# A change to a kernel

A Trainium2 kernel in raw Bass for eight cores. Each change is traced through the code before it is run; then its result is given, and at the end why.

## The inputs

From the reference program:

~~~python
kernel_name = 'mk_seq_postln_d1_jaxref_1024_255f34'
def setup_inputs(seed: int = 0):
    np.random.seed(seed)
    _w = jnp.asarray
    def _L0_attn_setup():
        import jax, jax.numpy as jnp
        import numpy as np
        D_MODEL = 1024
        N_HEADS = 16
        D_HEAD = D_MODEL // N_HEADS
        BLOCK = 128
        B, T = (2, 2048)
        def _flash_attention(Q, K, V, block_size, scale):
            Bb, H, Tt, d = Q.shape
            n_blocks = Tt // block_size
            Kb = K.reshape(Bb, H, n_blocks, block_size, d).transpose(2, 0, 1, 3, 4)
            Vb = V.reshape(Bb, H, n_blocks, block_size, d).transpose(2, 0, 1, 3, 4)
            starts = jnp.arange(n_blocks) * block_size
            q_pos = jnp.arange(Tt)
            def step(carry, xs):
                m, l, acc = carry
                kb, vb, st = xs
                scores = scale * jnp.einsum('bhtd,bhsd->bhts', Q, kb)
                kv_pos = st + jnp.arange(block_size)
                future = kv_pos[None, :] > q_pos[:, None]
                scores = jnp.where(future[None, None], -jnp.inf, scores)
                m_new = jnp.maximum(m, jnp.max(scores, axis=-1, keepdims=True))
                p = jnp.exp(scores - m_new)
                corr = jnp.exp(m - m_new)
                l = corr * l + jnp.sum(p, axis=-1, keepdims=True)
                acc = corr * acc + jnp.einsum('bhts,bhsd->bhtd', p, vb)
                return ((m_new, l, acc), None)
            m0 = jnp.full((Bb, H, Tt, 1), -jnp.inf, dtype=jnp.float32)
            l0 = jnp.zeros((Bb, H, Tt, 1), dtype=jnp.float32)
            a0 = jnp.zeros((Bb, H, Tt, d), dtype=jnp.float32)
            (m, l, acc), _ = jax.lax.scan(step, (m0, l0, a0), (Kb, Vb, starts))
            return acc / jnp.maximum(l, 1e-12)
        key = jax.random.key(seed)
        ks = jax.random.split(key, 5)
        x = jax.random.normal(ks[0], (B, T, D_MODEL), dtype=jnp.float32)
        def init_w(k):
            return jax.random.normal(k, (D_MODEL, D_MODEL), dtype=jnp.float32) / np.sqrt(D_MODEL).astype(np.float32)
        return {'x': x, 'Wq': init_w(ks[1]), 'Wk': init_w(ks[2]), 'Wv': init_w(ks[3]), 'Wo': init_w(ks[4])}
    _L0_attn_in = _L0_attn_setup()
    def _L0_ffn_setup():
        import jax, jax.numpy as jnp
        import numpy as np
        DIM = 1024
        HIDDEN = 3072
        SCALE = 1.0 / 127.0
        def _dequant(w_int, dtype):
            return w_int.astype(dtype) * jnp.asarray(SCALE, dtype)
        key = jax.random.key(seed)
        k_x, k_g, k_u, k_d = jax.random.split(key, 4)
        x = jax.random.normal(k_x, (4, 2048, DIM), dtype=jnp.float32)
        w_gate = jax.random.randint(k_g, (HIDDEN, DIM), -127, 128, dtype=jnp.int32)
        w_up = jax.random.randint(k_u, (HIDDEN, DIM), -127, 128, dtype=jnp.int32)
        w_down = jax.random.randint(k_d, (DIM, HIDDEN), -127, 128, dtype=jnp.int32)
        return {'x': x, 'w_gate': w_gate, 'w_up': w_up, 'w_down': w_down}
    _L0_ffn_in = _L0_ffn_setup()
    _d = {
        "L0_attn_x": _L0_attn_in["x"],
        "L0_attn_Wq": _L0_attn_in["Wq"],
        "L0_attn_Wk": _L0_attn_in["Wk"],
        "L0_attn_Wv": _L0_attn_in["Wv"],
        "L0_attn_Wo": _L0_attn_in["Wo"],
        "L0_ffn_w_gate": _L0_ffn_in["w_gate"],
        "L0_ffn_w_up": _L0_ffn_in["w_up"],
        "L0_ffn_w_down": _L0_ffn_in["w_down"],
    }
    _x0 = _d["L0_attn_x"]
    _d["L0_attn_x"] = jax.random.normal(jax.random.fold_in(jax.random.key(seed), 1), (4, 4096, 1024), dtype=_x0.dtype)
    del _x0
    return _d
~~~

## The kernel

This version passes the check below.

~~~python
import numpy as np
import ml_dtypes
from contextlib import ExitStack
import concourse.bass as bass
import concourse.mybir as mybir
from concourse.bass_utils import run_bass_kernel_spmd
F32 = mybir.dt.float32
BF16 = mybir.dt.bfloat16
I32 = mybir.dt.int32
AF = mybir.ActivationFunctionType
AX = mybir.AxisListType
ALU = mybir.AluOpType
SBUF_BASE = 16512
FULL_CFG = dict(D=1024, NH=16, DH=64, HID=3072, T=4096, B=4,
                SCALE=0.125, QSCALE=1.0 / 127.0, EPS=1e-5)
def _own_blocks(cfg, parity):
    return [2 * j + parity for j in range(cfg["T"] // 256)]
def _key_blocks(cfg, parity):
    out = []
    for g in range(cfg["T"] // 1024):
        out += [8 * g + 2 * j + parity for j in range(4)]
        out += [8 * g + 2 * j + 1 - parity for j in range(4)]
    return out
def preload_table_set(nc, set_name):
    from concourse.hw_specs import get_activation_tables
    names = list(get_activation_tables(nc.m.arch))
    idx = names.index(set_name)
    return nc.scalar.add_instruction(mybir.InstLoadActFuncSet(
        name=nc.get_next_instruction_name(), act_func_set_id=idx, ins=[], outs=[]))
class Sem:
    def __init__(self, stack, nc, name):
        self.h = stack.enter_context(nc.semaphore(name))
        self.n = 0
    def inc(self, instr, k=1):
        instr.then_inc(self.h, k)
        self.n += k
        return self.n
def wait(engine, sem, value):
    if value > 0:
        engine.wait_ge(sem.h, value)
def bank_steps(g):
    steps = []
    for kb in range(8 * g):
        steps.append(([(kb, 0, 512, 0)], None))
    own, oth = 8 * g, 8 * g + 4
    for base, m in ((own, 0), (oth, 1)):
        steps.append(([(base, 0, 512, 0)], (m, 1)))
    for base, m in ((own, 0), (oth, 1)):
        steps.append(([(base + 1, 128, 384, 0), (base + 3, 384, 128, 384)], (m, 384)))
    steps.append(([(own + 2, 256, 256, 0), (oth + 2, 256, 256, 256)], (2, 256)))
    return steps
def build_program(cfg):
    D, NH, HID, T = cfg["D"], cfg["NH"], cfg["HID"], cfg["T"]
    NCH = D // 128
    NHC = HID // 128
    TOWN = T // 2
    NTS = T // 512
    NBANK = TOWN // 512
    NPASS = NH // 2
    NTT = TOWN // 128
    NWB = 4
    NPT = 6
    NOS = 3
    QS = cfg["QSCALE"]
    VW = 4 * 65
    EPS = float(cfg["EPS"])
    nc = bass.Bass("TRN2", target_bir_lowering=False, num_devices=1)
    pe, dve, act, pool, sp_q = nc.tensor, nc.vector, nc.scalar, nc.gpsimd, nc.sync
    xP = nc.dram_tensor("xP", [NTS, 128, NCH * 512], F32, kind="ExternalInput").ap()
    xtok = nc.dram_tensor("xtok", [TOWN, D], F32, kind="ExternalInput").ap()
    wqP = nc.dram_tensor("wqP", [NPASS, 128, NCH * 128], F32, kind="ExternalInput").ap()
    wkP = nc.dram_tensor("wkP", [NPASS, 128, NCH * 128], F32, kind="ExternalInput").ap()
    wvP = nc.dram_tensor("wvP", [NPASS // 2, 128, NCH * 256], F32, kind="ExternalInput").ap()
    woP = nc.dram_tensor("woP", [128, NCH * D], F32, kind="ExternalInput").ap()
    wguP = nc.dram_tensor("wguP", [NHC, 128, 2 * D], I32, kind="ExternalInput").ap()
    wdP = nc.dram_tensor("wdP", [128, NHC * D], I32, kind="ExternalInput").ap()
    maskd = nc.dram_tensor("maskd", [128, 3 * 512], BF16, kind="ExternalInput").ap()
    identd = nc.dram_tensor("identd", [128, 128], BF16, kind="ExternalInput").ap()
    selfd = nc.dram_tensor("selfd", [128, 4], F32, kind="ExternalInput").ap()
    yout = nc.dram_tensor("yout", [TOWN, D], F32, kind="ExternalOutput").ap()
    linvd = nc.dram_tensor("linvd", [NPASS * NBANK, 1024], F32, kind="Internal").ap()
    wgub = nc.dram_tensor("wgub", [NHC, 128, 2 * D], BF16, kind="Internal").ap()
    wdb = nc.dram_tensor("wdb", [128, NHC * D], BF16, kind="Internal").ap()
    KB = 1024
    st = ExitStack()
    with st:
        def region(offset):
            at = [SBUF_BASE + offset]
            def place(name, shape, dtype):
                size = {F32: 4, BF16: 2}[dtype]
                for n in shape[1:]:
                    size *= n
                t = nc.alloc_sbuf_tensor_at(name, shape, dtype, offset=at[0])
                at[0] += (size + 31) // 32 * 32
                return t
            return place
        A0, B0, C0 = 0, 64 * KB, 112 * KB
        D0 = C0 + 58 * KB
        F0 = D0 + 28 * KB
        at_a = region(A0)
        xb = [at_a(f"xb{i}", [128, NCH * 512], BF16) for i in range(NTS)]
        at_a = region(A0)
        x1 = [at_a(f"x1_{t}", [128, D], F32) for t in range(NTT)]
        at_b = region(B0)
        ofm = at_b("ofm", [128, NCH * TOWN], BF16)
        wkq = [at_b(f"wkq{i}", [128, NCH * 128], BF16) for i in range(4)]
        wkb, wqb = [wkq[2], wkq[0]], [wkq[3], wkq[1]]
        wvb = [at_b(f"wvb{i}", [128, NCH * 256], BF16) for i in range(2)]
        at_b = region(B0 + 32 * KB)
        wob = at_b("wob", [128, NCH * D], BF16)
        at_b = region(B0)
        wd = at_b("wd", [128, NHC * D], BF16)
        at_c = region(C0)
        kbuf = [at_c(f"kbuf{i}", [128, T], BF16) for i in range(2)]
        qbuf = [at_c(f"qbuf{i}", [128, TOWN], BF16) for i in range(2)]
        vbuf = [at_c(f"vbuf{i}", [128, 32 * VW], BF16) for i in range(2)]
        at_c = region(C0)
        x1T = [at_c(f"x1T{i}", [128, NCH * 512], BF16) for i in range(4)]
        wgu = [at_c(f"wgu{i}", [128, 2 * D], BF16) for i in range(NWB)]
        ybf = [at_c(f"ybf{i}", [128, D], BF16) for i in range(3)]
        sgb = [at_c(f"sgb{i}", [128, 512], BF16) for i in range(2)]
        at_d = region(D0)
        pt = [at_d(f"pt{i}", [128, 1024], BF16) for i in range(NPT)]
        ostg = [at_d(f"ostg{i}", [65, 1024], F32) for i in range(NOS)]
        lb = [at_d("lb0", [64, 1024], F32)]
        at_d = region(D0)
        hbuf = at_d("hbuf", [128, NHC * 512], BF16)
        at_f = region(F0)
        sq = at_f("sq", [128, 2048], BF16)
        mk = at_f("mk", [128, 3 * 512], BF16)
        ident = at_f("ident", [128, 128], BF16)
        onesb = at_f("onesb", [128, 32], BF16)
        onesf = at_f("onesf", [128, 128], F32)
        self4 = at_f("self4", [128, 4], F32)
        epsc = at_f("epsc", [128, 1], F32)
        cbias = [at_f(f"cbias{i}", [128, 1], F32) for i in range(2)]
        red = at_f("red", [128, 4], F32)
        e8 = at_f("e8", [128, 8], F32)
        kq = at_f("kq", [128, 4], F32)
        lcol = [at_f(f"lcol{i}", [128, 8], F32) for i in range(4)]
        rcol = [at_f(f"rcol{i}", [128, 8], F32) for i in range(4)]
        st6 = [at_f(f"st6_{i}", [128, 12], F32) for i in range(2)]
        mv = [at_f(f"mv{t}", [128, 8], F32) for t in range(NTT)]
        s_pe = Sem(st, nc, "s_pe")
        s_dve = Sem(st, nc, "s_dve")
        s_act = Sem(st, nc, "s_act")
        s_ini = Sem(st, nc, "s_ini")
        s_xb = [Sem(st, nc, f"s_xb{i}") for i in range(NTS)]
        s_wk = [Sem(st, nc, f"s_wk{i}") for i in range(2)]
        s_wq = [Sem(st, nc, f"s_wq{i}") for i in range(2)]
        s_wv = [Sem(st, nc, f"s_wv{i}") for i in range(2)]
        s_lc = [Sem(st, nc, f"s_lc{i}") for i in range(4)]
        s_lw = [Sem(st, nc, f"s_lw{i}") for i in range(4)]
        s_lb = [Sem(st, nc, "s_lb0")]
        s_wo = Sem(st, nc, "s_wo")
        s_x1 = [Sem(st, nc, f"s_x1{i}") for i in range(4)]
        s_wg = [Sem(st, nc, f"s_wg{i}") for i in range(NWB)]
        s_wd = [Sem(st, nc, f"s_wd{i}") for i in range(6)]
        s_out = Sem(st, nc, "s_out")
        s_cv = Sem(st, nc, "s_cv")
        s_ini.inc(sp_q.dma_start(mk[:, :], maskd), 16)
        s_ini.inc(sp_q.dma_start(ident[:, :], identd), 16)
        s_ini.inc(sp_q.dma_start(self4[:, :], selfd), 16)
        dve.memset(onesb[:, :], 1.0)
        dve.memset(onesf[:, :], 1.0)
        dve.memset(epsc[:, :], EPS)
        for i in range(2):
            ones_at = vbuf[i][:, :].rearrange("p (k c) -> p k c", c=65)[:, :, 64:65]
            s_dve.inc(dve.memset(ones_at, 1.0))
        preset = s_dve.n
        preload_table_set(nc, "natural_log_exp_and_others")
        wk_at, wq_at, wv_at = {}, {}, {}
        def load_wk(p):
            wk_at[p] = s_wk[p % 2].inc(pool.dma_start(wkb[p % 2][:, :], wkP[p]), 16)
        def load_wq(p):
            wq_at[p] = s_wq[p % 2].inc(pool.dma_start(wqb[p % 2][:, :], wqP[p]), 16)
        def load_wv(v):
            wv_at[v] = s_wv[v % 2].inc(pool.dma_start(wvb[v % 2][:, :], wvP[v]), 16)
        def load_x(ts):
            s_xb[ts].inc(pool.dma_start(xb[ts][:, :], xP[ts]), 16)
        load_wk(0)
        load_x(0)
        load_wq(0)
        load_wv(0)
        for ts in range(1, NTS):
            load_x(ts)
        load_wk(1)
        load_wq(1)
        load_wv(1)
        att_ps = ExitStack()
        sps = [att_ps.enter_context(nc.psum_tensor(f"sps{i}", [128, 1024], F32))
               for i in range(2)]
        ops = att_ps.enter_context(nc.psum_tensor("ops", [65, 1024], F32))
        pp = [att_ps.enter_context(nc.psum_tensor(f"pp{i}", [128, 512], F32))
              for i in range(2)]
        pp_free = [0, 0]
        pp_turn = [0]
        def next_pp():
            i = pp_turn[0] % 2
            pp_turn[0] += 1
            return i
        k_ready, q_ready, v_ready, c_ready = {}, {}, {}, {}
        def k_group(p, ts):
            i = next_pp()
            wait(pe, s_dve, pp_free[i])
            wait(pe, s_wk[p % 2], wk_at[p])
            wait(pe, s_xb[ts], 16)
            for c in range(NCH):
                mm = pe.matmul(pp[i][:, :], wkb[p % 2][:, c * 128:(c + 1) * 128],
                               xb[ts][:, c * 512:(c + 1) * 512],
                               start=(c == 0), stop=(c == NCH - 1))
                if c < NCH - 1:
                    yield 1.0
            s_pe.inc(mm)
            wait(dve, s_pe, s_pe.n)
            s_dve.inc(dve.tensor_copy(kbuf[p % 2][:, ts * 512:(ts + 1) * 512], pp[i][:, :]))
            pp_free[i] = s_dve.n
            k_ready[p] = s_dve.n
            yield 1.0
        def q_group(p, g):
            i = next_pp()
            wait(pe, s_dve, pp_free[i])
            wait(pe, s_wq[p % 2], wq_at[p])
            wait(pe, s_xb[2 * g], 16)
            for c in range(NCH):
                mm = pe.matmul(pp[i][:, :], wqb[p % 2][:, c * 128:(c + 1) * 128],
                               xb[2 * g][:, c * 512:(c + 1) * 512],
                               start=(c == 0), stop=(c == NCH - 1))
                if c < NCH - 1:
                    yield 1.0
            s_pe.inc(mm)
            wait(dve, s_pe, s_pe.n)
            s_dve.inc(dve.tensor_scalar_mul(qbuf[p % 2][:, g * 512:(g + 1) * 512],
                                            pp[i][:, :], cfg["SCALE"]))
            pp_free[i] = s_dve.n
            q_ready[p] = s_dve.n
            yield 1.0
        def v_group(v, ts, half):
            i = next_pp()
            wait(pe, s_dve, pp_free[i])
            wait(pe, s_wv[v % 2], wv_at[v])
            wait(pe, s_xb[ts], 16)
            for b in range(2):
                t0 = (2 * half + b) * 128
                for c in range(NCH):
                    mm = pe.matmul(pp[i][:, b * 256:(b + 1) * 256],
                                   xb[ts][:, c * 512 + t0:c * 512 + t0 + 128],
                                   wvb[v % 2][:, c * 256:(c + 1) * 256],
                                   start=(c == 0), stop=(c == NCH - 1))
                    if b == 0 or c < NCH - 1:
                        yield 0.52
            s_pe.inc(mm)
            wait(dve, s_pe, s_pe.n)
            kb = ts * 4 + half * 2
            dst = vbuf[v % 2][:, kb * VW:(kb + 2) * VW].rearrange(
                "p (k c) -> p k c", c=65)[:, :, 0:64]
            src = pp[i][:, :].rearrange("p (k c) -> p k c", c=64)
            s_dve.inc(dve.tensor_copy(dst, src))
            pp_free[i] = s_dve.n
            v_ready[v] = s_dve.n
            yield 0.52
        sq_free = [0]
        sq_at = [0, 0]
        nrm_at = [0, 0, 0]
        act_c = [0]
        e8_free = [0]
        def squares(p, part):
            src = (kbuf[p % 2][:, 0:2048], kbuf[p % 2][:, 2048:4096], qbuf[p % 2][:, :])[part]
            wait(dve, s_dve, max(k_ready[p], q_ready.get(p, 0)))
            wait(dve, s_pe, sq_free[0])
            for h in range(2):
                s_dve.inc(dve.tensor_mul(sq[:, h * 1024:(h + 1) * 1024],
                                         src[:, h * 1024:(h + 1) * 1024],
                                         src[:, h * 1024:(h + 1) * 1024]))
            sq_at[0] = s_dve.n
        def norms(p, part):
            i = next_pp()
            wait(pe, s_dve, max(pp_free[i], sq_at[0], preset))
            for j in range(4):
                mm = pe.matmul(pp[i][32 * j:32 * j + 32, :], onesb[:, :],
                               sq[:, j * 512:(j + 1) * 512], start=True, stop=True)
            s_pe.inc(mm)
            sq_free[0] = s_pe.n
            wait(dve, s_pe, s_pe.n)
            s_dve.inc(dve.reduce_max(red[:, part:part + 1], pp[i][:, :], axis=AX.X))
            pp_free[i] = s_dve.n
            nrm_at[part] = s_dve.n
        def spread(p):
            wait(dve, s_ini, s_ini.n)
            wait(dve, s_dve, s_dve.n)
            wait(dve, s_pe, e8_free[0])
            s_dve.inc(dve.tensor_max(red[:, 0:1], red[:, 0:1], red[:, 1:2]))
            wait(dve, s_dve, s_dve.n)
            dve.tensor_scalar_mul(e8[:, 0:4], self4[:, :], red[:, 0:1])
            s_dve.inc(dve.tensor_scalar_mul(e8[:, 4:8], self4[:, :], red[:, 2:3]))
            sq_at[1] = s_dve.n
        def gather_max(p):
            i = next_pp()
            wait(pe, s_dve, max(pp_free[i], sq_at[1]))
            e8_free[0] = s_pe.inc(pe.matmul(pp[i][:, 0:8], onesf[:, :], e8[:, :],
                                            start=True, stop=True))
            wait(dve, s_pe, s_pe.n)
            wait(dve, s_act, act_c[0])
            s_dve.inc(dve.reduce_max(kq[:, 0:2], pp[i][:, 0:8].rearrange(
                "p (a b) -> p a b", a=2), axis=AX.X))
            pp_free[i] = s_dve.n
            sq_at[1] = s_dve.n
        def roots(p):
            wait(act, s_dve, sq_at[1])
            s_act.inc(act.activation(kq[:, 2:4], kq[:, 0:2], AF.Ln))
            wait(act, s_act, s_act.n)
            act_c[0] = s_act.inc(act.activation(kq[:, 0:2], kq[:, 2:4], AF.Exp, scale=0.5))
            wait(dve, s_act, s_act.n)
            c_ready[p] = s_dve.inc(dve.scalar_tensor_tensor(
                cbias[p % 2][:, 0:1], kq[:, 0:1], -1.0, kq[:, 1:2],
                op0=ALU.mult, op1=ALU.mult))
        def bound(p):
            squares(p, 0)
            yield 0.5
            norms(p, 0)
            squares(p, 1)
            yield 1.5
            norms(p, 1)
            squares(p, 2)
            yield 1.5
            norms(p, 2)
            spread(p)
            yield 1.5
            gather_max(p)
            yield 0.5
            roots(p)
            yield 0.0
        ALONE = 4.0
        def together(groups, stages):
            for g in groups:
                yield from g
                cost = next(stages, None)
                if cost is not None:
                    yield cost
            for cost in stages:
                yield cost + ALONE
        pending = []
        tick = [0]
        pieces = [(wgub[n], wguP[n]) for n in range(NHC)]
        pieces += [(wdb[:, n * 2 * D:(n + 1) * 2 * D], wdP[:, n * 2 * D:(n + 1) * 2 * D])
                   for n in range(NHC // 2)]
        def convert_piece():
            if pieces:
                to, of = pieces.pop(0)
                wait(pool, s_pe, s_pe.n)
                s_cv.inc(pool.dma_start(to, of), 16)
        def wo_load(n):
            s_wo.inc(pool.dma_start(wob[:, n * D:(n + 1) * D], woP[:, n * D:(n + 1) * D]), 16)
        def x1_load(t, x_done):
            wait(pool, s_pe, x_done)
            s_x1[t // 4].inc(pool.dma_start(x1[t][:, :], xtok[t * 128:(t + 1) * 128, :]), 16)
        def proj_kq(p):
            for ts in range(NTS):
                yield from k_group(p, ts)
                if ts % 2 == 1:
                    yield from q_group(p, ts // 2)
                    if p == NPASS - 1:
                        for k in range(4):
                            pending.append((tick[0] + 1 + 3 * k,
                                            lambda t=2 * ts - 2 + k, n=s_pe.n: x1_load(t, n)))
                        pending.sort(key=lambda e: e[0])
            if p + 2 < NPASS:
                wait(pool, s_pe, s_pe.n)
                load_wk(p + 2)
                load_wq(p + 2)
        def filler(p):
            if p + 1 >= NPASS:
                return
            v = (p + 2) // 2
            yield from proj_kq(p + 1)
            groups = []
            if 2 * v < NPASS:
                lo = 0 if p % 2 == 0 else NTS // 2
                groups = [v_group(v, ts, h) for ts in range(lo, lo + NTS // 2) for h in range(2)]
            yield from together(groups, bound(p + 1))
            if p % 2 == 1 and v + 1 < NPASS // 2:
                wait(pool, s_pe, s_pe.n)
                load_wv(v + 1)
        def filler_cost(p):
            if p + 1 >= NPASS:
                return 0.0
            cost = 12 * 8 + 5.5
            if p == NPASS - 2:
                cost += 6 * ALONE
            if 2 * ((p + 2) // 2) < NPASS:
                cost += 8 * 16 * 0.52
            return cost
        for ts in range(NTS):
            for _ in k_group(0, ts):
                pass
            if ts % 2 == 0:
                for _ in q_group(0, ts // 2):
                    pass
            if ts < NTS - 1:
                for h in range(2):
                    for _ in v_group(0, ts, h):
                        pass
            if ts == NTS // 2:
                squares(0, 0)
            if ts == NTS // 2 + 1:
                norms(0, 0)
        wait(pool, s_pe, s_pe.n)
        load_wk(2)
        load_wq(2)
        work = filler(0)
        rate = [filler_cost(0) / 68.0]
        credit = [0.0]
        def fill(least):
            if credit[0] < least:
                return
            while credit[0] > 0:
                cost = next(work, None)
                if cost is None:
                    credit[0] = 0.0
                    return
                credit[0] -= cost
        def ahead(units):
            for _ in range(units):
                next(work)
        squares(0, 1)
        for _ in v_group(0, NTS - 1, 0):
            pass
        norms(0, 1)
        squares(0, 2)
        for _ in v_group(0, NTS - 1, 1):
            pass
        norms(0, 2)
        spread(0)
        ahead(8)
        gather_max(0)
        ahead(4)
        roots(0)
        plan = []
        for p in range(NPASS):
            for g in range(NBANK):
                bs = bank_steps(g)
                for n, (segs, mask) in enumerate(bs):
                    plan.append(dict(p=p, g=g, unit=p * NBANK + g, segs=segs, mask=mask,
                                     first=(n == 0), last=(n == len(bs) - 1),
                                     opens=(g == 0 and n == 0)))
        exp_at = {}
        pt_at = {}
        pv_at = {}
        evac_at = [0]
        wo_ready = {}
        def scores(j):
            s = plan[j]
            p, g = s["p"], s["g"]
            buf = sps[j % 2]
            kt, qt = kbuf[p % 2], qbuf[p % 2]
            if j >= 2:
                wait(pe, s_act, exp_at[j - 2])
            if s["opens"]:
                wait(pe, s_dve, max(k_ready[p], q_ready[p]))
            for kb, q0, w, so in s["segs"]:
                for h in range(2):
                    r = slice(64 * h, 64 * h + 64)
                    mm = pe.matmul(buf[:, h * 512 + so:h * 512 + so + w],
                                   kt[r, kb * 128:kb * 128 + 128],
                                   qt[r, g * 512 + q0:g * 512 + q0 + w],
                                   start=True, stop=True)
            s_pe.inc(mm)
            wait(act, s_pe, s_pe.n)
            if s["opens"]:
                wait(act, s_dve, c_ready[p])
            exp_at[j] = s_act.inc(act.activation(pt[j % NPT][:, :], buf[:, :], AF.Exp,
                                                 bias=cbias[p % 2][:, 0:1]))
            pt_at[j] = (s_act, s_act.n)
        def masks(j):
            s = plan[j]
            if s["mask"] is None:
                return
            kind, stride = s["mask"]
            wait(dve, s_act, exp_at[j])
            if j == 0:
                wait(dve, s_ini, s_ini.n)
            t = pt[j % NPT][:, :]
            m = mk[:, kind * 512:(kind + 1) * 512]
            if stride == 1:
                tv = t.rearrange("p (h q) -> p h q", h=2)[:, :, 0:128]
                mv_ = m[:, 0:256].rearrange("p (h q) -> p h q", h=2)
            else:
                tv = t.rearrange("p (h b q) -> p h b q", h=2, q=128)[:, :, 0:4:stride // 128, :]
                mv_ = m.rearrange("p (h b q) -> p h b q", h=2, q=128)
            s_dve.inc(dve.tensor_mul(tv, tv, mv_))
            pt_at[j] = (s_dve, s_dve.n)
        def values(j, half_turn, turn_of_heads):
            s = plan[j]
            p = s["p"]
            vt = vbuf[(p // 2) % 2]
            if half_turn == 0:
                wait(pe, pt_at[j][0], pt_at[j][1])
                if s["first"]:
                    wait(pe, s_dve, evac_at[0])
                if s["opens"]:
                    wait(pe, s_dve, v_ready[p // 2])
            for kb, q0, w, so in s["segs"]:
                for half in range(2):
                    h = half ^ turn_of_heads
                    r = slice(64 * half, 64 * half + 64)
                    c0 = kb * VW + (2 * (p % 2) + h) * 65
                    mm = pe.matmul(ops[:, h * 512 + q0:h * 512 + q0 + w],
                                   vt[r, c0:c0 + 65],
                                   pt[j % NPT][r, h * 512 + so:h * 512 + so + w],
                                   start=(s["first"] and half_turn == 0),
                                   stop=(s["last"] and half_turn == 1),
                                   skip_group_check=True)
            pv_at[j] = s_pe.inc(mm)
        ostg_free = [0] * NOS
        lb_free = [0]
        def unit_out(u, j):
            o = ostg[u % NOS]
            wait(dve, s_pe, pv_at[j])
            wait(dve, s_dve, ostg_free[u % NOS])
            evac_at[0] = s_dve.inc(dve.tensor_copy(o[:, :], ops[:, :]))
            i = u % 4
            wait(sp_q, s_dve, s_dve.n)
            s_lc[i].inc(sp_q.dma_start(lcol[i][:, :], o[64:65, :]), 16)
        def unit_recip(u):
            i = u % 4
            wait(dve, s_lc[i], s_lc[i].n)
            wait(dve, s_lw[i], s_lw[i].n)
            s_dve.inc(dve.reciprocal(rcol[i][:, :], lcol[i][:, :]))
            wait(sp_q, s_dve, s_dve.n)
            s_lw[i].inc(sp_q.dma_start(
                linvd[u:u + 1, :].rearrange("o (p f) -> (o p) f", f=8), rcol[i][:, :]), 16)
            wait(sp_q, s_lw[i], s_lw[i].n)
            k = 0
            wait(sp_q, s_dve, lb_free[k])
            s_lb[k].inc(sp_q.dma_start(
                lb[k][:, :], linvd[u:u + 1, :].partition_broadcast(64)), 16)
        def unit_scale(u):
            k = 0
            p, g = u // NBANK, u % NBANK
            o = ostg[u % NOS]
            wait(dve, s_lb[k], s_lb[k].n)
            for h in range(2):
                s_dve.inc(dve.tensor_mul(
                    ofm[64 * h:64 * h + 64, p * TOWN + g * 512:p * TOWN + g * 512 + 512],
                    o[0:64, h * 512:(h + 1) * 512], lb[k][:, h * 512:(h + 1) * 512]))
            ostg_free[u % NOS] = s_dve.n
            lb_free[k] = s_dve.n
            wo_ready[u] = s_dve.n
        def settle(now):
            while pending and pending[0][0] <= now:
                pending.pop(0)[1]()
        def look_ahead(j):
            nonlocal work
            if j >= NJ:
                return
            s = plan[j]
            if s["opens"] and j > 0:
                for _ in work:
                    pass
                p = s["p"]
                work = filler(p)
                rate[0] = filler_cost(p) / 67.0
                credit[0] = 0.0
            scores(j)
        def finished(j):
            done = plan[j]
            if done["last"]:
                u = done["unit"]
                unit_out(u, j)
                late = (6, 13) if done["g"] == NBANK - 1 else (8, 18)
                pending.append((tick[0] + late[0], lambda u=u: unit_recip(u)))
                pending.append((tick[0] + late[1], lambda u=u: unit_scale(u)))
                pending.sort(key=lambda e: e[0])
            if done["p"] < NPASS - 1 and j % 13 == 12:
                convert_piece()
            n = j - (NJ - 136)
            if 0 <= n < 48 and n % 8 == 2:
                wait(pool, s_pe, s_pe.n)
                wo_load(2 + n // 8)
            if n in (68, 70):
                wait(pool, s_pe, s_pe.n)
                wo_load((n - 68) // 2)
        NJ = len(plan)
        periods = []
        for j in range(NJ):
            if periods and len(periods[-1]) == 1 and plan[periods[-1][0]]["unit"] == plan[j]["unit"]:
                periods[-1].append(j)
            else:
                periods.append([j])
        periods += [[], []]
        AT_END = 7.5
        scores(0)
        scores(1)
        begun, fresh = [], []
        for n, now in enumerate(periods):
            heads = n % 2
            tick[0] = now[0] if now else NJ
            if begun:
                wait(pe, s_pe, pv_at[begun[-1]])
            for j in begun:
                values(j, 1, heads)
                finished(j)
            if now and plan[now[0]]["first"]:
                steps = len(bank_steps(plan[now[0]]["g"]))
                share = max(0.0, rate[0] * steps - AT_END) / ((steps + 1) // 2)
            new_bank = bool(fresh) and plan[fresh[0]]["first"] and fresh[0] > 0
            if not new_bank:
                for j in fresh:
                    values(j, 0, heads)
            for j in now:
                look_ahead(j + 2)
                masks(j)
                settle(j)
            if new_bank:
                credit[0] += AT_END
            credit[0] += share
            fill(1.0)
            if new_bank:
                for j in fresh:
                    values(j, 0, heads)
            begun, fresh = fresh, now
        att_pe = s_pe.n
        att_act = s_act.n
        att_dve = s_dve.n
        att_ps.close()
        dps = [[st.enter_context(nc.psum_tensor(f"dps{i}_{h}", [128, 512], F32))
                for h in range(2)] for i in range(2)]
        ups = [st.enter_context(nc.psum_tensor(f"ups{i}", [128, 512], F32)) for i in range(2)]
        gps = st.enter_context(nc.psum_tensor("gps", [128, 512], F32))
        tps = st.enter_context(nc.psum_tensor("tps", [128, 1024], BF16))
        dps_free = [[(s_act, att_act)] * 2, [(s_act, att_act)] * 2]
        tps_free = [(s_dve, att_dve)]
        ybf_free = [att_pe] * 3
        ybf_at = {}
        x1T_at = {}
        def moments(t, h, ready):
            xv = x1[t][:, h * 512:(h + 1) * 512]
            wait(dve, s_dve, ready)
            s_dve.inc(dve.bn_stats(st6[t % 2][:, 6 * h:6 * h + 6], xv))
        def mean_var(t):
            m = mv[t]
            wait(dve, s_dve, s_dve.n)
            s_dve.inc(dve.bn_aggr(m[:, 0:2], st6[t % 2][:, :]))
            wait(dve, s_dve, s_dve.n)
            return s_dve.inc(dve.tensor_scalar_mul(m[:, 4:5], m[:, 0:1], -1.0))
        def rstd_shift(t, ready):
            m = mv[t]
            wait(act, s_dve, ready)
            s_act.inc(act.activation(m[:, 5:6], m[:, 1:2], AF.Ln, bias=epsc[:, 0:1]))
            wait(act, s_act, s_act.n)
            s_act.inc(act.activation(m[:, 2:3], m[:, 5:6], AF.Exp, scale=-0.5))
            wait(act, s_act, s_act.n)
            s_act.inc(act.activation(m[:, 3:4], m[:, 4:5], AF.Identity, scale=m[:, 2:3]))
            wait(act, s_act, s_act.n)
        def out_proj(t):
            g, i = t // 4, t % 2
            if t % 4 == 0:
                wait(pe, s_dve, max(wo_ready[p * NBANK + g] for p in range(NPASS)))
                if t == 0:
                    wait(pe, s_wo, s_wo.n)
            for h in range(2):
                wait(pe, dps_free[i][h][0], dps_free[i][h][1])
                for kc in range(NCH):
                    mm = pe.matmul(dps[i][h][:, :],
                                   ofm[:, kc * TOWN + t * 128:kc * TOWN + t * 128 + 128],
                                   wob[:, kc * D + h * 512:kc * D + h * 512 + 512],
                                   start=(kc == 0), stop=(kc == NCH - 1))
                s_pe.inc(mm)
                wait(dve, s_pe, s_pe.n)
                if h == 0:
                    wait(dve, s_x1[t // 4], s_x1[t // 4].n)
                xv = x1[t][:, h * 512:(h + 1) * 512]
                s_dve.inc(dve.tensor_add(xv, dps[i][h][:, :], xv))
                dps_free[i][h] = (s_dve, s_dve.n)
                moments(t, h, s_dve.n)
            ready = mean_var(t)
            rstd_shift(t, ready)
            wait(act, s_pe, ybf_free[t % 3])
            ybf_at[t] = s_act.inc(act.activation(ybf[t % 3][:, :], x1[t][:, :], AF.Identity,
                                                 bias=mv[t][:, 3:4], scale=mv[t][:, 2:3]))
        def turn(t):
            g, k = t // 4, t % 4
            wait(pe, s_act, ybf_at[t])
            wait(pe, tps_free[0][0], tps_free[0][1])
            for c in range(NCH):
                mm = pe.transpose(tps[:, c * 128:(c + 1) * 128],
                                  ybf[t % 3][:, c * 128:(c + 1) * 128], ident[:, :])
            ybf_free[t % 3] = s_pe.inc(mm)
            wait(act, s_pe, s_pe.n)
            dst = x1T[g][:, :].rearrange("p (c q) -> p c q", c=NCH)[:, :, k * 128:(k + 1) * 128]
            src = tps[:, :].rearrange("p (c q) -> p c q", c=NCH)
            x1T_at[g] = s_act.inc(act.copy(dst, src))
            tps_free[0] = (s_act, s_act.n)
        wgu_free = [att_pe] * NWB
        wgu_at = {}
        wgu_next = [0]
        def load_wgu():
            n = wgu_next[0]
            if n >= NBANK * NHC:
                return
            i = n % NWB
            wait(pool, s_pe, wgu_free[i])
            wgu_at[n] = s_wg[i].inc(pool.dma_start(wgu[i][:, :], wgub[n % NHC]), 16)
            wgu_next[0] += 1
        wd_next = [0]
        def load_wd():
            n = wd_next[0]
            if n < 6:
                s_wd[n].inc(pool.dma_start(wd[:, n * 4 * D:(n + 1) * 4 * D],
                                           wdb[:, n * 4 * D:(n + 1) * 4 * D]), 16)
                wd_next[0] += 1
        wait(pool, s_cv, s_cv.n)
        for _ in range(NWB):
            load_wgu()
        LAG = 2
        for t in range(NTT + LAG):
            if t == 2:
                settle(NJ + 100)
                ofm_done = s_dve.n
            if t >= LAG:
                turn(t - LAG)
            if t < NTT:
                out_proj(t)
            if t == NTT - 1:
                wait(pool, s_pe, s_pe.n)
        gps_free = [0]
        ups_free = [0, 0]
        sgb_free = [0, 0]
        h_at = {}
        h_free = [0]
        def gate_up(g):
            xt = x1T[g]
            wait(pe, s_act, x1T_at[g])
            for hc in range(NHC):
                n = g * NHC + hc
                i = n % NWB
                j = hc % 2
                wait(pe, s_wg[i], wgu_at[n])
                wait(pe, s_act, gps_free[0])
                if n == 0:
                    wait(pe, s_dve, max(pp_free))
                for c in range(NCH):
                    mm = pe.matmul(gps[:, :], wgu[i][:, c * 128:(c + 1) * 128],
                                   xt[:, c * 512:(c + 1) * 512],
                                   start=(c == 0), stop=(c == NCH - 1))
                g_done = s_pe.inc(mm)
                wait(pe, s_dve, ups_free[j])
                for c in range(NCH):
                    mm = pe.matmul(ups[j][:, :], wgu[i][:, D + c * 128:D + (c + 1) * 128],
                                   xt[:, c * 512:(c + 1) * 512],
                                   start=(c == 0), stop=(c == NCH - 1))
                wgu_free[i] = s_pe.inc(mm)
                wait(act, s_pe, g_done)
                wait(act, s_dve, sgb_free[j])
                gps_free[0] = s_act.inc(act.activation(sgb[j][:, :], gps[:, :], AF.Silu, scale=QS))
                wait(dve, s_pe, max(wgu_free[i], h_free[0]))
                wait(dve, s_act, s_act.n)
                h_at[hc] = s_dve.inc(dve.scalar_tensor_tensor(
                    hbuf[:, hc * 512:(hc + 1) * 512], ups[j][:, :], QS * QS, sgb[j][:, :],
                    op0=ALU.mult, op1=ALU.mult))
                ups_free[j] = s_dve.n
                sgb_free[j] = s_dve.n
                load_wgu()
                if hc % 2 == 0:
                    load_wd()
        ln2_ready = {}
        def finish_tile(t):
            rstd_shift(t, ln2_ready[t])
            if t == NTT - 1:
                both = s_act.n
                s_act.inc(act.activation(x1[t][:, 0:512], x1[t][:, 0:512], AF.Identity,
                                         bias=mv[t][:, 3:4], scale=mv[t][:, 2:3]))
                wait(sp_q, s_act, s_act.n)
                s_out.inc(sp_q.dma_start(yout[t * 128:(t + 1) * 128, 0:512],
                                         x1[t][:, 0:512]), 16)
                wait(dve, s_act, both)
                s_dve.inc(dve.tensor_scalar(x1[t][:, 512:D], x1[t][:, 512:D], mv[t][:, 2:3],
                                            mv[t][:, 3:4], ALU.mult, ALU.add))
                wait(sp_q, s_dve, s_dve.n)
                s_out.inc(sp_q.dma_start(yout[t * 128:(t + 1) * 128, 512:D],
                                         x1[t][:, 512:D]), 16)
                return
            s_act.inc(act.activation(x1[t][:, :], x1[t][:, :], AF.Identity,
                                     bias=mv[t][:, 3:4], scale=mv[t][:, 2:3]))
            wait(sp_q, s_act, s_act.n)
            s_out.inc(sp_q.dma_start(yout[t * 128:(t + 1) * 128, :], x1[t][:, :]), 16)
        def down(g):
            preload_table_set(nc, "natural_log_exp_and_others")
            for k in range(4):
                t = 4 * g + k
                i = t % 2
                for h in range(2):
                    wait(pe, dps_free[i][h][0], dps_free[i][h][1])
                    for hc in range(NHC):
                        if k == 0 and h == 0:
                            wait(pe, s_dve, h_at[hc])
                            if g == 0 and hc % 4 == 0:
                                wait(pe, s_wd[hc // 4], 16)
                        mm = pe.matmul(dps[i][h][:, :],
                                       hbuf[:, hc * 512 + k * 128:hc * 512 + k * 128 + 128],
                                       wd[:, hc * D + h * 512:hc * D + h * 512 + 512],
                                       start=(hc == 0), stop=(hc == NHC - 1))
                    s_pe.inc(mm)
                    wait(dve, s_pe, s_pe.n)
                    xv = x1[t][:, h * 512:(h + 1) * 512]
                    wait(dve, s_act, ybf_at[t])
                    s_dve.inc(dve.scalar_tensor_tensor(xv, xv, mv[t][:, 2:3], dps[i][h][:, :],
                                                       op0=ALU.mult, op1=ALU.add))
                    dps_free[i][h] = (s_dve, s_dve.n)
                    moments(t, h, s_dve.n)
                ln2_ready[t] = mean_var(t)
                if g > 0:
                    finish_tile(t - 4)
                if g == NBANK - 1:
                    finish_tile(t)
            h_free[0] = s_pe.n
        for g in range(NBANK):
            preload_table_set(nc, "silu_and_others")
            gate_up(g)
            down(g)
        wait(sp_q, s_out, s_out.n)
    return nc
def make_core_inputs(cfg, x, wq, wk, wv, wo, wg, wu, wd):
    bf = ml_dtypes.bfloat16
    tril = np.triu(np.ones((128, 128), np.float32))
    D, HID, T = cfg["D"], cfg["HID"], cfg["T"]
    nch, nhc, npass = D // 128, HID // 128, cfg["NH"] // 2
    def rows_by_chunk(w, cols):
        n = w.shape[0] // cols
        return np.ascontiguousarray(
            w.T.reshape(nch, 128, n, cols).transpose(2, 1, 0, 3)).reshape(n, 128, nch * cols)
    wqP = rows_by_chunk(wq, 128)
    wkP = rows_by_chunk(wk, 128)
    wvP = rows_by_chunk(wv, 256)
    woP = np.ascontiguousarray(
        wo.T.reshape(nch, 128, D).transpose(1, 0, 2)).reshape(128, nch * D)
    wguP = np.ascontiguousarray(np.concatenate(
        [rows_by_chunk(wg, 128), rows_by_chunk(wu, 128)], axis=2))
    wdP = np.ascontiguousarray(
        wd.T.reshape(nhc, 128, D).transpose(1, 0, 2)).reshape(128, nhc * D)
    identv = np.eye(128, dtype=np.float32).astype(bf)
    selfv = np.zeros((128, 4), np.float32)
    for s in range(4):
        selfv[32 * s, s] = 1.0
    in_maps = []
    for c in range(2 * cfg["B"]):
        b, H = c // 2, c % 2
        cols = np.concatenate([np.arange(g * 128, (g + 1) * 128) for g in _own_blocks(cfg, H)])
        keys = np.concatenate([np.arange(g * 128, (g + 1) * 128) for g in _key_blocks(cfg, H)])
        xk = x[b][keys]
        xP = np.ascontiguousarray(
            xk.reshape(T // 512, 512, nch, 128).transpose(0, 3, 2, 1)).reshape(
                T // 512, 128, nch * 512)
        other = np.full((128, 128), float(H), np.float32)
        maskv = np.concatenate([tril] * 4 + [other] * 4 + [tril, other] * 2, axis=1).astype(bf)
        in_maps.append(dict(
            xP=xP, xtok=np.ascontiguousarray(x[b][cols]), wqP=wqP, wkP=wkP, wvP=wvP,
            woP=woP, wguP=wguP, wdP=wdP, maskd=maskv, identd=identv, selfd=selfv))
    return in_maps
def assemble_output(cfg, results):
    T, D, B = cfg["T"], cfg["D"], cfg["B"]
    out = np.empty((B, T, D), np.float32)
    for c, r in enumerate(results):
        b, H = c // 2, c % 2
        cols = np.concatenate([np.arange(g * 128, (g + 1) * 128) for g in _own_blocks(cfg, H)])
        out[b, cols, :] = np.asarray(r["yout"])
    return out
def kernel(L0_attn_x, L0_attn_Wq, L0_attn_Wk, L0_attn_Wv, L0_attn_Wo,
           L0_ffn_w_gate, L0_ffn_w_up, L0_ffn_w_down):
    cfg = FULL_CFG
    x = np.ascontiguousarray(np.asarray(L0_attn_x, dtype=np.float32))
    in_maps = make_core_inputs(
        cfg, x,
        np.asarray(L0_attn_Wq, np.float32), np.asarray(L0_attn_Wk, np.float32),
        np.asarray(L0_attn_Wv, np.float32), np.asarray(L0_attn_Wo, np.float32),
        np.asarray(L0_ffn_w_gate, np.int32), np.asarray(L0_ffn_w_up, np.int32),
        np.asarray(L0_ffn_w_down, np.int32))
    nc = build_program(cfg)
    res = run_bass_kernel_spmd(nc, in_maps, core_ids=list(range(2 * cfg["B"])))
    return assemble_output(cfg, res.results)
~~~

## The check

Each version is built for the chip and then run in the instruction-level simulator with its race detector on. The run must end, and the outputs must be finite and agree with the reference within bounds. A version can fail by a data race, a semaphore race, a deadlock, NaN or inf, wrong values, a read of memory that it has not written, or a refusal by the build. The simulator fills memory that was never written with NaN and refuses most reads of bytes that still belong to an earlier tile.

## Change 1, to the kernel above

~~~diff
--- before.py
+++ after.py
@@ -331,14 +331,17 @@
             roots(p)
             yield 0.0
         ALONE = 4.0
+        BREAK = -2.0
         def together(groups, stages):
             for g in groups:
                 yield from g
                 cost = next(stages, None)
                 if cost is not None:
                     yield cost
+                    yield BREAK
             for cost in stages:
                 yield cost + ALONE
+                yield BREAK
         pending = []
         tick = [0]
         pieces = [(wgub[n], wguP[n]) for n in range(NHC)]
@@ -415,6 +418,8 @@
                 return
             while credit[0] > 0:
                 cost = next(work, None)
+                if cost == BREAK:
+                    return
                 if cost is None:
                     credit[0] = 0.0
                     return
@@ -594,7 +599,10 @@
         begun, fresh = [], []
         for n, now in enumerate(periods):
             heads = n % 2
-            tick[0] = now[0] if now else NJ
+            tick[0] = now[-1] if now else NJ
+            if now:
+                look_ahead(now[0] + 2)
+                masks(now[0])
             if begun:
                 wait(pe, s_pe, pv_at[begun[-1]])
             for j in begun:
@@ -607,10 +615,10 @@
             if not new_bank:
                 for j in fresh:
                     values(j, 0, heads)
-            for j in now:
+            for j in now[1:]:
                 look_ahead(j + 2)
                 masks(j)
-                settle(j)
+            settle(tick[0])
             if new_bank:
                 credit[0] += AT_END
             credit[0] += share
~~~

### Trace

1. The diff, hunk by hunk.
 - `BREAK = -2.0` is added, and `together` yields it after each stage cost. It touches no buffer.
 - `fill` returns on `cost == BREAK`, leaving `credit[0]` as it stands.
 - In the period loop, `tick[0]` becomes `now[-1]`. `look_ahead(now[0] + 2)` and `masks(now[0])` move ahead of the `values(j, 1, heads)` loop. They touch `sps[j % 2]`, `pt[j % NPT]`, `s_pe`, `s_act` and `s_dve`.
 - The later loop covers `now[1:]`, and `settle(tick[0])` is called once per period, after it. This touches the `pending` closures, hence `lcol`, `rcol`, `lb`, `ofm` and `x1`.

2. `BREAK` and the consumers of the generator. `fill` compares before subtracting, so -2.0 never enters the credit, and `None == BREAK` is false, so exhaustion still reaches its own branch. `ahead(8)` and `ahead(4)` call `next(work)` 12 times. The first k groups yield 8 each, so these calls stay inside `proj_kq(1)`, before `together`. The drain `for _ in work: pass` ignores the values. Closed: the marker only changes how much is taken per period, and the drain at each opening step takes the rest.

3. Does an early return break an order inside `bound`? Each stage issues its own waits, such as `wait(dve, s_pe, sq_free[0])` and `wait(pe, s_dve, max(pp_free[i], sq_at[0], preset))`. The values are read when the generator runs, and stage order is unchanged. More distance between stages adds work in front of them but removes no wait. Closed.

4. The new tick and the single settle. Could `unit_recip(u+1)` be issued before `unit_scale(u)`, so that `lb_free[0]` is stale for `lb[0]`? The closest case is u with g = 3 followed by g = 0. Let a be the first step of unit u+1. Its five steps form periods (a,a+1), (a+2,a+3), (a+4). Unit u has 29 steps and ends in a single-step period, so it is finished two periods later, in (a+2,a+3), at tick a+3. Its scale is due at a+3+13 = a+16. Unit u+1 ends at a+4 and is finished in (a+7,a+8), so its recip is due at a+8+8 = a+16. The tie goes to the earlier append because `sort` is stable. Scale is issued first and `lb_free` is current. Closed.

5. `ostg` has three slots. The unit that reuses slot u % 3 is u+3, and the intervening units hold at least 5+13+21 = 39 steps. Every scale is due within 18 ticks, and `unit_out` waits on `ostg_free`. Closed.

6. The moved scores and PSUM. `scores(j)` with j = now[0]+2 has `wait(pe, s_act, exp_at[j - 2])`. That is the exponential of now[0], issued one period before. So `sps[j % 2]` has been read before the new matmuls write it, and placement does not matter to the bank. Closed for PSUM.

7. The same call also issues `act.activation(pt[j % NPT][:, :], buf[:, :], AF.Exp, ...)`. Which step's data is in that slot, and has it been read in full? `NPT = 6`. With full pairs, now = (a, a+1), fresh = (a-2, a-1), begun = (a-4, a-3). The slot of a+2 is (a+2) % 6, the same as (a-4) % 6, so its previous owner is begun[0]. That step still needs its second half turn, `values(j, 1, heads)`, which reads `pt[j % NPT][r, ...]` for both row halves.

8. First trips by hand. Unit 0 has `len(bank_steps(0))` = 2+2+1 = 5 steps, so the periods are [0,1], [2,3], [4], [5,6] and so on.
 - Before the loop: scores 0 and 1 fill pt0 and pt1.
 - n=0, now [0,1]: scores 2 and 3 fill pt2 and pt3. `begun` and `fresh` are empty.
 - n=1, now [2,3], fresh [0,1]: scores 4 fills pt4, then `values(0,0)` and `values(1,0)`, then scores 5 fills pt5.
 - n=2, now [4], begun [0,1], fresh [2,3]: `look_ahead(6)` runs first. Its exponential writes pt[6 % 6] = pt0. After it in the text come `wait(pe, s_pe, pv_at[begun[-1]])` and `values(0, 1, 0)`, which reads pt0.

9. What orders the exponential of step 6 against `values(0,1)`? The activation waits for `s_pe.n`, the count of the scores(6) matmul. That matmul precedes `values(0,1)` on the PE queue. The Trainium skill's TensorE page says matmuls start and complete in program order, so this count covers only what was queued before it, namely `values(0,0)` and `values(1,0)`. In the old text `values(0,1)` stood ahead of scores(6), and that same wait covered it. In the moved text it does not.

10. Is there an order the other way, making the result definite though wrong? `values` waits on `pt_at` only `if half_turn == 0`. In the second half turn the only preceding wait is `pv_at[begun[-1]]`, a PE count from the first half turn. Neither `exp_at[6]` nor any later ACT value is awaited before pt0 is read. `masks(4)`, called in between, waits on DVE and touches pt4. So the ACT write and the PE read of pt0 are unordered in both directions.

11. A middle trip with full pairs, for instance inside unit 3: a-4 is read by `values(a-4,1)` just after the exponential of a+2 is released into its slot. The overlap recurs in each such period. For now[1:], scores(a+3) takes the slot of a-3 and is still issued after the begun loop, so its `s_pe` wait covers that read. Only the first step of each pair is exposed. At the end, `look_ahead` returns for j >= NJ, and the empty periods issue nothing early.

12. `finished` and the opening drain. When `look_ahead` opens a new pass ahead of the begun values, it drains filler that writes the next pass's K/Q buffers and the other V buffer, the same targets as before. The new filler is advanced only by `fill`, later in the period. No nearer fault appears here.

13. Weighing. Only step 7's access survives: pt0 is written by ScalarE for step 6 while TensorE's second half turn of step 0 reads it, with no semaphore either way. It is certain in the instruction stream from period 2 and needs no special data. Wrong sums could follow, but a race detector should report the unordered pair first. No wait cycle forms. The forecast is a data race on `pt`.

Verdict before the run: it fails with a data race (chance of passing: 3 in 100).

### Result

The version failed with a data race.

~~~text
RaceCondition: Single-core race (core 0)
WRITE(pt0_95) without proper synchronization with prior op READ(pt0_95) which is PE instruction #406, but this WRITE is only synchronized with PE instructions through #405.
Prior Instruction I-794 :  PE Matmult out=[dt.float32@ops_set:[[1024, 65], [1, 512]]] in=[dt.bfloat16@pt0_95_set:[[1024, 64], [1, 512]], dt.bfloat16@vbuf0_80_set:[[8320, 64], [1, 65]]] start_tensor_calc=False stop_tensor_calc=False tile_size=(64, 128) tile_position=(0, 0) 
Current Instruction I-790 : ACT Activation out=[dt.bfloat16@pt0_95_set:[[1024, 128], [1, 1024]]] in=[dt.float32@sps0_set:[[1024, 128], [1, 1024]], dt.float32@cbias0_113_set:[[1, 128], [1, 1]], 1, 0] func=ActivationFunctionType.Exp  update:S[s_act]++1
~~~

## Trying a fix

Steps 8 and 9 found it. The WRITE is ACT I-790, step 6's exponential into `pt0_95`; the READ is PE I-794, #406, from `values(0, 1, 0)`, while the write is covered only through #405. One repair is to put `begun[0]`'s second half turn before the early `look_ahead`; a seventh slot does not fit the 28 KiB D region as it is laid out.

~~~diff
--- before.py
+++ after.py
@@ -601,10 +601,13 @@
             heads = n % 2
             tick[0] = now[-1] if now else NJ
+            if begun:
+                wait(pe, s_pe, pv_at[begun[-1]])
+            for j in begun[:1]:
+                values(j, 1, heads)
+                finished(j)
             if now:
                 look_ahead(now[0] + 2)
                 masks(now[0])
-            if begun:
-                wait(pe, s_pe, pv_at[begun[-1]])
-            for j in begun:
+            for j in begun[1:]:
                 values(j, 1, heads)
                 finished(j)
~~~

The slot of now[0]+2 belonged to now[0]-4, which is at the earliest `begun[0]`. Its last read now precedes the new scores on PE, so the activation's `s_pe` wait covers it; `begun[1]` owns a different slot. Tile sizes and counts stay as they were, and every wait still names work issued before it, so no cycle forms. The remaining risk is a fault hidden in the later settle or in the `BREAK` returns; the orders recounted there hold. Chance of passing: 92 in 100.

The patched version passed the check.

The pass bears out the cause and the single order that was missing; the patched version was not run on a chip. The patch cures the fault: `begun[0]`'s second half turn again precedes the scores of `now[0] + 2`. The text before the run should say that `now[0]-4` is at the latest `begun[0]`, not at the earliest: for now = [5, 6] it is step 1, read in full one period before, while `begun[0]` is step 2. It gives up the early issue ahead of that half turn, and keeps it ahead of `begun[1]`'s, of the fresh values, and for `masks(now[0])`. No hunk was tested alone. The code shows no other place to mend.

## Why change 1 failed

The rule comes from the message and the code: a slot that another engine reads may be rewritten only with proper synchronization with its last read, here a count that covers that read. Before the change, the begun loop queued that read ahead of the new scores matmul. The exponential's `wait(act, s_pe, s_pe.n)` therefore covered it, since PE completes matmuls in order. On a chip the engines run independently, so overwritten probabilities could enter the sums; that is not run.

The trace in hindsight. The forecast was right. Steps 7 to 10 decided it. Step 6 is inexact in one detail: after a single-step period the exponential of now[0] was issued two periods before, as for step 5 when now = [5, 6], and its conclusion stands. In step 5 the 39 steps are those of units u+1, u+2 and u+3 together, from the end of u to the end of u+3; the two units in between can hold as few as 18, and the conclusion stands. The last claim of step 11 about exposure is too narrow: the reported period [4] holds a single step and is exposed too. The case in step 12 never arises: every unit has an odd number of steps, so an opening step is always looked up by the second step of a pair, after the begun loop. The patched version keeps the `BREAK` marker and the single `settle(tick[0])`, so its pass supports steps 2 to 5, in the simulator only. It also keeps the look-ahead of now[0] ahead of `values(j, 0, heads)`, which the trace did not fault, and ahead of the second half turn of `begun[1]`, whose slot the new exponential does not take. The opposite order raised in step 10 is not reported separately; the repair puts the read first.

To carry over. When a look-ahead that fills a rotating buffer is moved earlier, compute which step last held that slot, and check that the semaphore count taken at the new place still covers that step's final read, including a second half turn.
